# A change to a kernel

A Trainium2 kernel in raw Bass. Each change is traced through the code before it is run; then its result is given, and at the end why.

## The inputs

The reference program's inputs, by name, type and shape:

~~~text
x: float32 [4, 512, 512]
ctx_2048: float32 [4, 512, 512]
mask_Bx1xS2_ff0: float32 [4, 1, 512]
L0_attn_W_in: float32 [512, 1536]
L0_attn_b_in: float32 [1536]
L0_attn_W_out: float32 [512, 512]
L0_attn_b_out: float32 [512]
L0_attn_gamma: float32 [512]
L0_attn_beta: float32 [512]
L0_ffn_W_q: float32 [512, 128]
L0_ffn_keys: float32 [2, 64, 64]
L0_ffn_down_embed: float32 [1024, 512]
L0_ffn_up_embed: float32 [1024, 512]
L0_ffn_gate_w: float32 [512, 2048]
L0_ffn_up_w: float32 [512, 2048]
L0_ffn_down_w: float32 [2048, 512]
~~~

## The kernel

This version passes the check below. Parts that the changes do not touch are left out, as marked.

~~~python
from contextlib import ExitStack
import numpy as np
import concourse.bass as bass
from concourse import mybir
F32 = mybir.dt.float32
F32R = mybir.dt.float32r
BF16 = mybir.dt.bfloat16
I32 = mybir.dt.int32
U32 = mybir.dt.uint32
ALU = mybir.AluOpType
ACT = mybir.ActivationFunctionType
AX = mybir.AxisListType
P = 128
B, S, D = 4, 512, 512
KC = D // P
NT = B * S // P
TB = S // P
ROT = D // 2
F = 2048
GF = 256
GC = GF // P
NG = F // GF
# ... lines 23 to 29 left out
UNITS = NG * TB
# ... lines 31 to 51 left out
        self.eng, self.sem, self.base, self.n = eng, sem, 0, 0
    def did(self, instruction):
        instruction.then_inc(self.sem, 1)
        self.n += 1
        return self.n
    def wait(self, n=None):
        self.eng.wait_ge(self.sem, self.base + (self.n if n is None else n))
def decoder_layer(nc, x, ctx, mask, w_in, b_in, w_out, b_out, gamma, beta, w_q, keys, down_embed, up_embed,
# ... lines 60 to 63 left out
    out_tiles = out.rearrange("b s d -> (b s) d").rearrange("(b k p h) d -> b k p (h d)", b=B, k=2, p=P)
# ... lines 65 to 71 left out
    with ExitStack() as whole:
        def sem(name):
            return whole.enter_context(nc.semaphore(name))
        def keep(name, shape, dt):
            return whole.enter_context(nc.sbuf_tensor(name, shape, dt))
        gu = [whole.enter_context(nc.psum_tensor(f"gu{i}", [P, 512], F32)) for i in range(4)]
        ob = [whole.enter_context(nc.psum_tensor(f"ob{i}", [P, 512], F32)) for i in range(4)]
        xall = keep("xall", [P, NT * D], F32)
# ... lines 80 to 118 left out
        with ExitStack() as first:
            def sb(name, shape, dt):
                return first.enter_context(nc.sbuf_tensor(name, shape, dt))
# ... lines 122 to 180 left out
            def tile(j):
                return xall[:, j * D:(j + 1) * D]
# ... lines 183 to 225 left out
            def _(pool):
# ... lines 227 to 233 left out
                def x_rstd(p):
                    b, first, count = X_PARTS[p]
                    cols = slice(b * TB + first, b * TB + first + count)
                    pool.wait_ge(var_ready, p + 1)
                    nc.gpsimd.tensor_tensor(rstd[:, cols], var_eps[:, cols], neg_half[:, 0:count], ALU.pow).then_inc(rstd_ready, 1)
                def add_bias(b):
# ... lines 240 to 242 left out
                    nc.gpsimd.dma_start(xall[:, b * TB * D:(b + 1) * TB * D].rearrange("p (t n) -> p t n", t=TB), half_bo[:].unsqueeze(1).broadcast_to([P, TB, D]),
                                        accum_op=ALU.add).then_inc(xb_in, 16)
                def weight(b, i):
# ... lines 246 to 251 left out
                    nc.gpsimd.tensor_tensor(wgt[:, i % 2], rnorm[:, i % 2, 0:1], rnorm[:, i % 2, 1:2], ALU.mult).then_inc(wgt_ready, 1)
                def add_products(b, i):
# ... lines 254 to 256 left out
                    nc.gpsimd.dma_start(totals[b % 2][:], prod[:, i % 2], accum_op=ALU.add).then_inc(total_in, 16)
                def mix_total(b):
# ... lines 259 to 264 left out
                    nc.gpsimd.tensor_tensor(plain.rearrange("p (n t) -> p n t", t=2), plain.rearrange("p (n t) -> p n t", t=2),
                                            apart.rearrange("p (n t) -> p n t", t=2)[:, :, ::-1], ALU.add).then_inc(total_mixed, 1)
# ... lines 267 to 292 left out
                def minus_mean2(cols):
                    nc.gpsimd.tensor_scalar(minus_m2[:, cols], mv2[:, cols, 0], -1.0, None, ALU.mult).then_inc(minus_ready, 1)
                def last_z_rstd(cols):
                    nc.gpsimd.tensor_tensor(rstd2[:, cols], var2[:, cols], neg_half[:, cols], ALU.pow).then_inc(rstd2_ready, 1)
# ... lines 297 to 310 left out
            def _(act):
# ... lines 312 to 347 left out
                def query(b, c):
# ... lines 349 to 354 left out
                    nc.scalar.activation(qT[:, c], ob[2 + c % 2][:], ACT.Identity, bias=b_q[:, c:c + 1]).then_inc(qt_out, 1)
# ... lines 356 to 428 left out
                act.wait_ge(kv_mm, NT)
# ... lines 430 to 445 left out
                def high_down():
                    act.wait_ge(w_in_s[0], 32)
                    act.wait_ge(qt_mm, KC * B)
                    nc.scalar.activation(down_s[0][0], w_stage[0].rearrange("p (c n) -> p c n", c=GC), ACT.Copy).then_inc(whi_done, 1)
# ... lines 450 to 457 left out
            def _(dve):
# ... lines 459 to 462 left out
                def x_variance(p):
# ... lines 464 to 469 left out
                    nc.vector.tensor_scalar(var_eps[:, a:a + count], mv[:, a:a + count, 1], LN_EPS, None, ALU.add).then_inc(var_ready, 1)
# ... lines 471 to 475 left out
                def normalise(p):
# ... lines 477 to 480 left out
                    for i in range(first, first + count):
                        j = TB * b + i
                        nc.vector.tensor_scalar(xhat[:, i], tile(j), mv[:, j, 0:1], rstd[:, j:j + 1], ALU.subtract, ALU.mult).then_inc(xhat_done, 1)
                def low_w(c):
                    dve.wait_ge(w_hi_done, c + 1)
                    nc.vector.tensor_tensor(w_lo[:, c, D:3 * D], w_stage_of(c), w_hi[:, c, D:3 * D].bitcast(F32), ALU.subtract).then_inc(w_lo_done, 1)
                def low_wq():
                    dve.wait_ge(wq_hi_done, 1)
                    nc.vector.tensor_tensor(w_lo[:, :, 0:D], qT[:], w_hi[:, :, 0:D].bitcast(F32), ALU.subtract).then_inc(wq_lo_done, 1)
                def low_wo():
                    dve.wait_ge(wo_hi_done, 1)
                    nc.vector.tensor_tensor(wo_lo[:].rearrange("p c n -> p (c n)"), stage[0][:], wo_hi[:].rearrange("p c n -> p (c n)").bitcast(F32), ALU.subtract).then_inc(wo_lo_done, 1)
                def low(p, c):
                    cols = part_cols(p)
                    dve.wait_ge(hi_done, KC * p + c + 1)
                    nc.vector.tensor_tensor(xn_lo[:, c, cols], xs[:, c % 2, cols], xn_hi[:, c, cols].bitcast(F32), ALU.subtract).then_inc(lo_done, 1)
# ... lines 497 to 499 left out
                def ctx_quantise(n):
# ... lines 501 to 504 left out
                    nc.vector.scalar_tensor_tensor(ctx_q[:, b * KC * D:(b + 1) * KC * D], stage[0][:].bitcast(BF16)[:, 0:KC * D], ROUND_SUBNORMAL, stage[1][:], ALU.max, ALU.subtract).then_inc(c_quant, 1)
                def largest(amax):
                    nc.vector.tensor_reduce(amax1[:, 0:1], amax, AX.X, ALU.max).then_inc(amax_t, 1)
                def scale_row():
# ... lines 509 to 515 left out
                    nc.vector.tensor_scalar(arow[0:1, 0:1], arow[0:1, 2:3], FP8_MAX, None, ALU.mult).then_inc(arow_done, 1)
                def scale_all():
                    dve.wait_ge(amax_b, 2)
                    nc.vector.tensor_copy(scale_c[:], ob[1][:, 2 * P:2 * P + 2]).then_inc(scale_done, 1)
                def diagonal():
                    dve.wait_ge(amax_t, 2)
                    dve.wait_ge(sq_done, 2 * NT)
                    nc.vector.tensor_scalar(on_diag, ident[:], amax1[:, 0:1], 1.0 / FP8_MAX, ALU.mult, ALU.mult).then_inc(diag_done, 1)
# ... lines 524 to 528 left out
                def add_kv_bias(b, i):
# ... lines 530 to 535 left out
                    nc.vector.tensor_tensor(kv[:, i % 2, 1], gu[2 * (i % 2) + 1][:], b_kv[:, D:2 * D], ALU.add).then_inc(kv_out, 1)
                def products(b, i):
# ... lines 538 to 561 left out
                    nc.vector.tensor_tensor(rotated, rotated, sinp, ALU.add).then_inc(prod_done, 1)
                def last_total():
                    dve.wait_ge(total_in, 16 * (3 * LAST + 2))
                    dve.wait_ge(prod_done, NT)
# ... lines 566 to 574 left out
                    nc.vector.tensor_tensor(plain.rearrange("p (n t) -> p n t", t=2), plain.rearrange("p (n t) -> p n t", t=2),
                                            apart.rearrange("p (n t) -> p n t", t=2)[:, :, ::-1], ALU.add).then_inc(total_mixed, 1)
                def multiplier(b):
                    dve.wait_ge(asum_mm, b + 1)
                    nc.vector.tensor_scalar(amul[:], ob[0][:, 0:KC], 0.5, 0.5, ALU.mult, ALU.add).then_inc(amul_done, 1)
                def low_y(b, c):
# ... lines 581 to 583 left out
                    nc.vector.scalar_tensor_tensor(y_lo[:, c], qT[:, c], amul[:, c:c + 1], y_hi[:, c].bitcast(F32), ALU.mult, ALU.subtract).then_inc(ylo_done, 1)
                def residual(b, i):
# ... lines 586 to 588 left out
                    nc.vector.scalar_tensor_tensor(tile(j), tile(j), 2.0, att_bank(b, i)[:], ALU.mult, ALU.add).then_inc(z_done, 1)
                    dve.wait_ge(z_done, j + 1)
                    own.did(nc.vector.bn_stats(stat6[:, i], tile(j)))
                def variance(tiles):
# ... lines 593 to 597 left out
                    nc.vector.tensor_scalar(var2[:, a:e], mv2[:, a:e, 1], LN_EPS, None, ALU.add).then_inc(var2_ready, 1)
# ... lines 599 to 612 left out
                def shift_last():
                    j = TB * LAST + TB - 1
                    nc.vector.tensor_scalar(tile(j), tile(j), mv2[:, TB - 1, 0:1], None, ALU.subtract).then_inc(x1_shifted, 1)
                    dve.wait_ge(x1_shifted, 1)
                    largest_x1(j)
                def low_ffn(s, part):
                    dve.wait_ge(whi_done, s + 1)
                    nc.vector.tensor_tensor(part[1], w_stage[s].rearrange("p (c n) -> p c n", c=KC), part[0].bitcast(F32), ALU.subtract).then_inc(wlo_done, 1)
# ... lines 621 to 640 left out
                for b in range(B):
# ... lines 642 to 653 left out
                    if b == 0:
                        dve.wait_ge(hb_in, 16)
                        nc.vector.tensor_scalar(half_bo[:], half_bo[:], 0.5, None, ALU.mult).then_inc(half_done, 1)
# ... lines 657 to 747 left out
                dve.wait_ge(x1_done, NT)
                own.did(nc.vector.tensor_tensor(amax_x[:, TB * LAST:NT], amax_x[:, TB * LAST:NT], rstd2[:], ALU.mult))
                own.wait()
                dve.wait_ge(x1_done, NT)
# ... lines 752 to 757 left out
            def _(pe):
# ... lines 759 to 762 left out
                def gather_largest():
                    pe.wait_ge(xs_done, KC * (part_of(2) + 1))
                    pe.wait_ge(amax_t, 1)
                    nc.tensor.transpose(ob[1][0:1, P:2 * P], amax1[:, 0:1], ident[:]).then_inc(amax_b, 1)
                def spread():
                    pe.wait_ge(arow_done, 1)
                    nc.tensor.matmul(ob[1][:, 2 * P:2 * P + 2], ones_row, arow[0:1, 0:2], start=True, stop=True).then_inc(amax_b, 1)
                def largest_everywhere():
                    pe.wait_ge(ones_ready, 1)
                    pe.wait_ge(diag_done, 1)
                    nc.tensor.matmul(ob[2][:, 0:P], ones_sq, on_diag, start=True, stop=True).then_inc(amax_b, 1)
                def transposes(p, c):
# ... lines 775 to 781 left out
                    for i in range(first, first + count):
                        if c == 0:
                            pe.wait_ge(xhat_done, TB * b + i + 1)
                        last = nc.tensor.transpose(x_bank(p, c)[:, i * P:(i + 1) * P], xhat[:, i, c * P:(c + 1) * P], ident[:])
                    last.then_inc(xt_mm, 1)
                def part_of_tile(b, i):
                    return part_of(b) if b else i // 2
                def key_value_high(b, i, k):
# ... lines 790 to 793 left out
                    cols = slice(i * P, (i + 1) * P)
# ... lines 795 to 799 left out
                def key_value_low(b, i, k):
                    pe.wait_ge(lo_done, KC * part_of_tile(b, i) + k + 1)
                    cols = slice(i * P, (i + 1) * P)
                    for n in range(2):
                        last = nc.tensor.matmul(gu[2 * (i % 2) + n][:], xn_lo[:, k, cols], w_hi[:, k, (1 + n) * D:(2 + n) * D], start=False, stop=(k == KC - 1))
                    if k == KC - 1:
                        last.then_inc(kv_mm, 1)
# ... lines 807 to 817 left out
                def token_sums(b, chunks):
# ... lines 819 to 821 left out
                    for c in chunks:
                        halved = 0 if c * P < ROT else 1
                        last = nc.tensor.matmul(ob[0][:, c:c + 1], totals[b % 2][:, c * P:(c + 1) * P], sum_cols[:, halved:halved + 1], start=(c == 0), stop=(c == KC - 1), skip_group_check=True)
                    if c == KC - 1:
                        last.then_inc(asum_mm, 1)
                def query(b, c, sums=None):
# ... lines 828 to 837 left out
                    for k in range(KC):
                        if sums is not None and k == KC - 1:
                            token_sums(sums, range(KC))
                        last = three(ob[2 + c % 2][:], w_hi[:, k, c * P:(c + 1) * P], w_lo[:, k, c * P:(c + 1) * P], xn_hi[:, k], xn_lo[:, k], k == 0, k == KC - 1)
                    last.then_inc(qt_mm, 1)
                def attention(b, i):
# ... lines 844 to 856 left out
                    ts = slice(i * P, (i + 1) * P)
                    if i == 0:
# ... lines 859 to 862 left out
                        for k in range(KC):
                            pe.wait_ge(ylo_done, KC * b + k + 1)
                            last = nc.tensor.matmul(att_bank(b, i)[:], y_lo[:, k, ts], wo_hi[:, k], start=False, stop=(k == KC - 1))
                    else:
                        for k in range(KC):
                            last = three(att_bank(b, i)[:], y_hi[:, k, ts], y_lo[:, k, ts], wo_hi[:, k], wo_lo[:, k], k == 0, k == KC - 1)
                    last.then_inc(att_mm, 1)
# ... lines 870 to 892 left out
                for b in range(B):
# ... lines 894 to 906 left out
                    if b == LAST:
                        break
# ... lines 909 to 934 left out
                for i in range(TB):
                    pe.wait_ge(kv_out, NT - 1 + i // 2)
                    for c in range(KC):
                        last = nc.tensor.transpose(gu[i][:, c * P:(c + 1) * P], xall[:, i * D + c * P:i * D + (c + 1) * P], ident[:])
                    last.then_inc(x1t_mm, 1)
                for i in range(TB):
                    attention(LAST, i)
                def keep_running(count):
                    for _ in range(count):
                        nc.tensor.transpose(ob[3][:, 0:P], ident[:], ident[:])
                pe.wait_ge(z_done, NT - 2)
                keep_running(16)
                pe.wait_ge(z_done, NT)
                keep_running(8)
                pe.wait_ge(x1_done, NT - 1)
# ... lines 950 to 952 left out
        with ExitStack() as second:
            def sb(name, shape, dt):
                return second.enter_context(nc.sbuf_tensor(name, shape, dt))
            x2_hi = sb("x2_hi", [P, KC, NT * P], F32R)
            x2_lo = sb("x2_lo", [P, KC, NT * P], F32R)
            wq_s = [down_s[1][h][:, 0, :].rearrange("p (c n) -> p c n", c=KC) for h in range(2)]
            mid = [sb(f"mid{c}", [P, 512], F32) for c in range(GC)]
            h_hi = sb("h_hi", [P, GC, 512], F32R)
            h_lo = sb("h_lo", [P, GC, 512], F32R)
# ... lines 962 to 968 left out
            best = sb("best", [P, NT, TOPK], F32)
            pick = sb("pick", [P, NT, TOPK], F32)
            prob = sb("prob", [P, NT, TOPK + 1], F32)
            pick_i = sb("pick_i", [P, NT, TOPK], I32)
            row_i = [sb(f"row_i{i}", [P, TOPK], I32) for i in range(2)]
            denom = sb("denom", [P, NT], F32)
# ... lines 975 to 977 left out
            stat6b = sb("stat6b", [P, 2, TB, 6], F32)
            mv3 = sb("mv3", [P, 2, TB, 2], F32)
            var3 = sb("var3", [P, 2, TB], F32)
            rstd3 = sb("rstd3", [P, 2, TB], F32)
# ... lines 982 to 990 left out
            m_q = [half[:, i * D:(i + 1) * D] for half in (scratch[:, 7 * D:8 * D].bitcast(BF16), x2_tok[0][:].bitcast(BF16)) for i in range(2)]
            x_q = scratch[:, 4 * D:6 * D].bitcast(BF16).rearrange("p (t c n) -> p t c n", t=TB, c=KC)
            ctx_f32 = ctx_q[:].bitcast(F32)
            qT = ctx_f32[:, 0:NT * P]
            routing = ctx_f32[:, NT * P:2 * NT * P].rearrange("p (b k s h n) -> p b k s h n", b=B, k=2, s=2, h=2)
            pairs = scratch[:, 0:TB * NK].rearrange("p (t a b) -> p t a b", t=TB, a=TOPK)
            chosen = scratch[:, TB * NK:2 * TB * NK].rearrange("p (t a b) -> p t a b", t=TB, a=TOPK)
            at_u = scratch[:, 2 * TB * NK:2 * TB * NK + 3 * TB * TOPK].bitcast(U32).rearrange("p (w t a) -> p w t a", w=3, t=TB)
            at_f = scratch[:, 3 * TB * NK:3 * TB * NK + 2 * TB * TOPK].rearrange("p (w t a) -> p w t a", w=2, t=TB)
            sel_f = scratch[:, 4 * TB * NK:4 * TB * NK + 4 * TB * TOPK].rearrange("p (w t a) -> p w t a", w=4, t=TB)
            rows = [ctx_f32[:, k * 2 * D:(k + 1) * 2 * D] for k in range(4)] + [scratch[:, k * 2 * D:(k + 1) * 2 * D] for k in range(4)]
            h_end = [w[:, 2 * (NG % 2), D:3 * D].rearrange("p (c n) -> p c n", c=GC) for w in (w_hi, w_lo)]
            def h_of(n):
                return h_end if n == UNITS - 1 else (h_hi, h_lo)
            key_in, x2_out, row_in, x2_in = sem("key_in"), [sem(f"x2_out{b}") for b in range(B)], sem("row_in"), [sem("x2_in0"), sem("x2_in1")]
            y_scaled, y_done, q_done, cross_mm, z2_done, v3_ready, r3_ready, x2_done, x2t_mm, h2_done, l2_done = (
                sem(n) for n in ("y_scaled", "y_done", "q_done", "cross_mm", "z2_done", "v3_ready", "r3_ready", "x2_done", "x2t_mm", "h2_done", "l2_done"))
            gate_mm, up_mm, silu_done, mid_done, hhi_done, hlo_done, down_mm, acc_done = (
                sem(n) for n in ("gate_mm", "up_mm", "silu_done", "mid_done", "hhi_done", "hlo_done", "down_mm", "acc_done"))
# ... lines 1010 to 1016 stand in the diff
            block = second.enter_context(nc.Block())
            def tile(j):
                return xall[:, bass.ds(j * D, D)]
            def x1t_bank(b, i):
                return i if b < 2 else i % 2
            def x2t_bank(b, i):
                return (gu if b else ob)[i]
            def load_index(g, r):
                return 3 * g + r + 1 if g else r
            PICKS = [(t, k) for t in range(NT) for k in range(TOPK + 1)]
            N_SLOTS = 3 * (EXPERT_UNITS[1] - EXPERT_UNITS[0])
            def dots_before(n, s):
                slot = 3 * (n - EXPERT_UNITS[0]) + s
                return len(PICKS) * min(max(slot, 0), N_SLOTS) // N_SLOTS
# ... lines 1031 to 1037 left out
            def _(sp):
                def load(m, g, r):
# ... lines 1040 to 1042 left out
                    half, done = w_stage[m % 2], w_in_s[m % 2]
                    if r == 3:
                        sp.dma_start(half[:, 0:KC * P].rearrange("p (c n) -> p c n", c=KC), w_q_v).then_inc(done, 16)
                    elif r == 2:
                        sp.dma_start(half.rearrange("p (c n) -> p c n", c=GC), down_v[:, g]).then_inc(done, 16)
                    else:
                        sp.dma_start(half.rearrange("p (c n) -> p c n", c=KC), (gate_v, up_v)[r][:, :, g * GF:(g + 1) * GF]).then_inc(done, 16)
                def store_x2(b):
                    sp.wait_ge(x2_done, TB * (b + 1))
                    sp.dma_start(x2_dram[:, b * TB * D:(b + 1) * TB * D], xall[:, b * TB * D:(b + 1) * TB * D]).then_inc(x2_out[b], 16)
# ... lines 1053 to 1057 left out
                for half in range(2):
                    for s in range(2):
                        sp.dma_start(key_sb[half * DQ:(half + 1) * DQ, s, half], keys[s]).then_inc(key_in, 16)
# ... lines 1061 to 1082 left out
                waiting += [(unit_of_dot((TOPK + 1) * (t - 1) - 1), 1, t, 0) for t in range(2, NT)]
# ... lines 1084 to 1088 left out
                def store_pair(b, k):
                    sp.wait_ge(y_out, TB * b + 2 * k + 2)
                    j = TB * b + 2 * k
                    sp.dma_start(out_tiles[b, k], xall[:, j * D:(j + 2) * D]).then_inc(stored, 16)
                def store_tile(b, i):
                    j = TB * b + i
                    sp.dma_start(out_tiles[b, i // 2][:, (i % 2) * D:(i % 2 + 1) * D], xall[:, j * D:(j + 1) * D]).then_inc(stored, 16)
                for b in range(B - 2):
                    for k in range(2):
                        store_pair(b, k)
                store_pair(B - 2, 0)
                for i in range(2, TB):
                    sp.wait_ge(y_out, TB * (B - 2) + i + 1)
                    store_tile(B - 2, i)
# ... lines 1103 to 1112 stand in the diff
                return ap if r == 2 else ap.rearrange("p c n -> p (c n)")
            def stage_of(r, slot):
                if r == 2:
                    return w_stage[slot].rearrange("p (c n) -> p c n", c=GC)
                return w_stage[slot][:, 0:KC * P] if r == 3 else w_stage[slot]
            @block.gpsimd
            def _(pool):
                own = Steps(pool, s_psteps)
                own.base, own.n = 0, TB * B + 2 * (B - 1)
                def low_w(m, g_set, r, slot):
                    pool.wait_ge(whi_done, m + 1)
                    hi, lo = parts(g_set, r)
                    nc.gpsimd.tensor_tensor(flat(lo, r), stage_of(r, slot), flat(hi, r).bitcast(F32), ALU.subtract).then_inc(wlo_done, 1)
                def low_h(n, c):
                    pool.wait_ge(hhi_done, GC * n + c + 1)
                    hi, lo = h_of(n)
                    nc.gpsimd.tensor_tensor(lo[:, c], mid[c][:], hi[:, c].bitcast(F32), ALU.subtract).then_inc(hlo_done, 1)
# ... lines 1130 to 1133 left out
                def power_pair(k):
                    pool.wait_ge(v3_ready, k + 1)
                    cols = slice(2 * k, 2 * k + 2)
                    nc.gpsimd.tensor_tensor(rstd2[:, cols], var2[:, cols], neg_half[:, cols], ALU.pow).then_inc(r3_ready, 1)
                def gather(t, k):
# ... lines 1139 to 1142 left out
                    nc.gpsimd.indirect_dma_start(rows[k], None, table_dram[:, :], bass.IndirectOffsetOnAxis(ap=row_i[t % 2][:, k:k + 1], axis=0),
# ... lines 1144 to 1172 left out
                def final_power(b):
                    pool.wait_ge(var_out, b + 1)
                    nc.gpsimd.tensor_tensor(rstd3[:, b % 2], var3[:, b % 2], neg_half[:, 0:TB], ALU.pow).then_inc(rstd_out, 1)
                def follow(n, s):
                    for t, k in PICKS[sums_before(n, s):sums_before(*next_slot(n, s))]:
                        if k < TOPK and t + 1 < NT:
                            gather(t + 1, k)
                last = (B - 1) % 2
                def late_rstd(i):
                    parity, cols = (B - 2 + i // TB) % 2, slice(i % TB, i % TB + 1)
                    pool.wait_ge(squared_late, i + 1)
                    nc.gpsimd.tensor_scalar(var3[:, parity, cols], late_square[:, i:i + 1], 1.0 / D, LN_EPS, ALU.mult, ALU.add).then_inc(pool_late, 1)
                    pool.wait_ge(pool_late, i + 1)
                    nc.gpsimd.tensor_tensor(rstd3[:, parity, cols], var3[:, parity, cols], neg_half[:, cols], ALU.pow).then_inc(rstd_out, 1)
                for n in range(BODY, UNITS):
                    follow(n, 0)
                    low_h(n, 0)
                    if n == UNITS - 1:
# ... lines 1191 to 1197 left out
                    if UNITS - TB < n < UNITS - 1:
                        final_power(n - (UNITS - TB) - 1)
                    follow(n, 2)
                def late_shifts(i):
                    pool.wait_ge(rstd_out, B - 2 + i + 1)
                    nc.gpsimd.tensor_tensor(late_shift[:, i:i + 1], late_minus[:, i:i + 1], rstd3[:, last, i % TB:i % TB + 1], ALU.mult).then_inc(shift_done, 1)
# ... lines 1204 to 1210 left out
                pool.wait_ge(var_out, B - 1)
                nc.gpsimd.tensor_tensor(rstd3[:, last, 3:4], var3[:, last, 3:4], neg_half[:, 3:4], ALU.pow).then_inc(rstd_out, 1)
            @block.scalar
            def _(act):
                def high_w(m, g, g_set, r, slot):
# ... lines 1216 to 1219 left out
                    elif r == 2:
                        act.wait_ge(down_mm, TB * TB * (g - 1))
                    else:
                        act.wait_ge(up_mm, GC * TB * (g - 1))
                    hi = parts(g_set, r)[0]
                    nc.scalar.activation(flat(hi, r), stage_of(r, slot), ACT.Copy).then_inc(whi_done, 1)
                def scale_y(b, i):
# ... lines 1227 to 1230 left out
                    nc.scalar.activation(y_q[i], gu[x1t_bank(b, i)][:], ACT.Copy, scale=scale_x[:, 0:1]).then_inc(y_scaled, 1)
# ... lines 1232 to 1248 left out
                def silu(n, c):
                    act.wait_ge(gate_mm, GC * n + c + 1)
                    if n:
                        act.wait_ge(hlo_done, GC * (n - 1) + c + 1)
                    nc.scalar.activation(mid[c][:], gu[2 * c][:], ACT.Silu).then_inc(silu_done, 1)
                def high_h(n, c):
                    act.wait_ge(mid_done, GC * n + c + 1)
                    if n and n < UNITS - 1:
                        act.wait_ge(down_mm, TB * n)
# ... lines 1258 to 1296 left out
                for b in range(B):
                    act.wait_ge(query_mm, b + 1)
                    nc.scalar.activation(qT[:, b * S:(b + 1) * S].rearrange("p (k m o) -> p k o m", k=2, o=2), gu[b][:].rearrange("p (k o m) -> p k o m", k=2, o=2),
# ... lines 1300 to 1303 left out
                for b in range(B):
                    act.wait_ge(route_mm, b + 1)
                    nc.scalar.activation(routing[:, b].rearrange("p k s h n -> p (k s h n)"), gu[b][:], ACT.Copy).then_inc(route_out, 1)
# ... lines 1307 to 1326 left out
                def late_normalise(i):
                    j = TB * (B - 2) + i
                    act.wait_ge(shift_done, i - TB + 1)
                    nc.scalar.activation(tile(j), tile(j), ACT.Identity, bias=late_shift[:, i:i + 1],
                                         scale=rstd3[:, (B - 1) % 2, i % TB:i % TB + 1]).then_inc(y_act, 1)
                silu(BODY, 0)
                for n in range(BODY, UNITS):
                    experts(n, 0)
                    if n == UNITS - 1:
                        high_h(n, 0)
                        late_deviation(0)
                        late_deviation(1)
                    silu(n, 1)
                    experts(n, 1)
                    if n < UNITS - 1:
                        high_h(n, 0)
                    high_h(n, 1)
                    if n % TB and n // TB + 1 < NG:
                        g, r = n // TB + 1, n % TB - 1
                        m = load_index(g, r)
                        high_w(m, g, g % 2, r, m % 2)
                    if n + 1 < UNITS:
                        silu(n + 1, 0)
                    experts(n, 2)
                for i in range(2, TB + 2):
                    late_deviation(i)
# ... lines 1353 to 1358 stand in the diff
                own.base, own.n = 0, first_steps[0]
                def raise_y(b, i):
                    dve.wait_ge(y_done, TB * b + i + 1)
                    if b and i == 0:
                        dve.wait_ge(cross_mm, TB * b)
                    return own.did(nc.vector.scalar_tensor_tensor(y_q[i], m_q[i], ROUND_SUBNORMAL, y_q[i], ALU.max, ALU.add))
                def lower_y(i, raised):
                    own.wait(raised)
                    nc.vector.scalar_tensor_tensor(x_q[:, i].rearrange("p c n -> p (c n)"), m_q[i], ROUND_SUBNORMAL, y_q[i], ALU.max, ALU.subtract).then_inc(q_done, 1)
                def quantise(b, tiles):
                    for i in tiles:
                        lower_y(i, raise_y(b, i))
                def residual(b, tiles):
                    for i in tiles:
# ... lines 1373 to 1375 left out
                        nc.vector.scalar_tensor_tensor(tile(j), ob[i][:], unscale[:], tile(j), ALU.mult, ALU.add).then_inc(z2_done, 1)
                        dve.wait_ge(z2_done, j - TB + 1)
                        own.did(nc.vector.bn_stats(stat6[:, i], tile(j)))
                def variance():
                    own.wait()
                    for i in range(TB):
                        own.did(nc.vector.bn_aggr(mv2[:, i], stat6[:, i]))
                    own.wait()
                    nc.vector.tensor_scalar(var2[:], mv2[:, :, 1], LN_EPS, None, ALU.add).then_inc(v3_ready, 1)
                def first_residual(i):
                    dve.wait_ge(cross_mm, i + 1)
                    dve.wait_ge(xm_in[0], 16)
                    own.did(nc.vector.scalar_tensor_tensor(tile(i), ob[i][:], unscale[:], tile(i), ALU.mult, ALU.add, accum_out=z_sum[:, i:i + 1]))
                    own.wait()
                    nc.vector.tensor_scalar(z_minus[:, i:i + 1], z_sum[:, i:i + 1], -1.0 / D, None, ALU.mult).then_inc(minus_first, 1)
                def first_variance(k):
                    cols = slice(2 * k, 2 * k + 2)
                    dve.wait_ge(squared, 2 * k + 2)
                    nc.vector.tensor_scalar(var2[:, cols], z_square[:, cols], 1.0 / D, LN_EPS, ALU.mult, ALU.add).then_inc(v3_ready, 1)
                def first_normalise(i):
                    dve.wait_ge(r3_ready, i // 2 + 1)
                    nc.vector.tensor_scalar(tile(i), tile(i), z_minus[:, i:i + 1], rstd2[:, i:i + 1], ALU.add, ALU.mult).then_inc(x2_done, 1)
                def normalise(b):
                    dve.wait_ge(r3_ready, b + 2)
                    for i in range(TB):
                        nc.vector.tensor_scalar(tile(TB * b + i), tile(TB * b + i), mv2[:, i, 0:1], rstd2[:, i:i + 1], ALU.subtract, ALU.mult).then_inc(x2_done, 1)
                def low_x2(b, tiles=range(TB)):
                    for i in tiles:
                        j = TB * b + i
                        dve.wait_ge(h2_done, j + 1)
                        nc.vector.tensor_tensor(x2_lo[:, :, j * P:(j + 1) * P], x2t_bank(b, i)[:].rearrange("p (c t) -> p c t", c=KC), x2_hi[:, :, j * P:(j + 1) * P].bitcast(F32), ALU.subtract).then_inc(l2_done, 1)
                def first_low_w(m, r, slot):
                    dve.wait_ge(whi_done, m + 1)
                    hi, lo = parts(0, r)
                    nc.vector.tensor_tensor(flat(lo, r), stage_of(r, slot), flat(hi, r).bitcast(F32), ALU.subtract).then_inc(wlo_done, 1)
                def middle(n, c):
                    dve.wait_ge(silu_done, GC * n + c + 1)
                    dve.wait_ge(up_mm, GC * n + c + 1)
                    nc.vector.tensor_tensor(mid[c][:], gu[2 * c + 1][:], mid[c][:], ALU.mult).then_inc(mid_done, 1)
                def accumulate(n, tb, first=False, tiles=range(TB)):
# ... lines 1416 to 1419 left out
                    for i in tiles:
                        dve.wait_ge(down_mm, TB * n + i + 1)
                        nc.vector.tensor_tensor(tile(TB * tb + i), ob[i][:], tile(TB * tb + i), ALU.add).then_inc(acc_done, 1)
                def route(g):
                    ts = slice(TB * g, TB * g + TB)
# ... lines 1425 to 1432 left out
                    own.did(nc.vector.tensor_tensor(pairs, route8[:, :, 0].unsqueeze(3).broadcast_to([P, TB, TOPK, TOPK]),
                                                    route8[:, :, 1].unsqueeze(2).broadcast_to([P, TB, TOPK, TOPK]), ALU.add))
# ... lines 1435 to 1450 left out
                    for s in range(2):
                        own.did(nc.vector.tensor_tensor(chosen, at_f[:, s].unsqueeze(3).broadcast_to(wide), iota8[:].unsqueeze(1).unsqueeze(1).broadcast_to(wide), ALU.is_equal))
                        own.wait()
                        own.did(nc.vector.tensor_tensor(chosen, chosen, sel_f[:, s].unsqueeze(2).broadcast_to(wide), ALU.mult))
                        own.wait()
                        own.did(nc.vector.tensor_reduce(sel_f[:, 2 + s], chosen, AX.X, ALU.add))
                        own.wait()
                    own.did(nc.vector.scalar_tensor_tensor(pick[:, ts], sel_f[:, 2], float(NK), sel_f[:, 3], ALU.mult, ALU.add))
                    own.did(nc.vector.tensor_tensor(prob[:, ts, 0:TOPK], best[:, ts], best[:, ts, 0:1].broadcast_to([P, TB, TOPK]), ALU.subtract))
# ... lines 1460 to 1495 left out
                def add_expert(pos):
# ... lines 1497 to 1501 left out
                    nc.vector.scalar_tensor_tensor(tile(t), row[:, D:2 * D], coef[:, t % 2, k:k + 1], tile(t), ALU.mult, ALU.add).then_inc(pick_done, 1)
# ... lines 1503 to 1565 left out
                def add_down(unit, i):
                    dve.wait_ge(down_mm, TB * unit + i + 1)
                    j = TB * (unit % TB) + i
                    nc.vector.tensor_tensor(tile(j), ob[i][:], tile(j), ALU.add).then_inc(acc_done, 1)
                def final_stats(b, i):
                    dve.wait_ge(acc_done, TB * (UNITS - TB + b) + i + 1)
                    own.did(nc.vector.bn_stats(stat6b[:, b % 2, i], tile(TB * b + i)))
                def add_with_sum(i):
                    n = TB * (UNITS - 2) + i
                    dve.wait_ge(down_mm, n + 1)
                    j = TB * (B - 2) + i
                    nc.vector.scalar_tensor_tensor(tile(j), ob[i % TB][:], 1.0, tile(j), ALU.mult, ALU.add, accum_out=late_sum[:, i:i + 1]).then_inc(acc_done, 1)
                    dve.wait_ge(acc_done, n + 1)
                    nc.vector.tensor_scalar(late_minus[:, i:i + 1], late_sum[:, i:i + 1], -1.0 / D, None, ALU.mult).then_inc(minus_done, 1)
                def late_normalise(i):
                    dve.wait_ge(rstd_out, B - 2 + i + 1)
                    j = TB * (B - 2) + i
                    nc.vector.tensor_scalar(tile(j), tile(j), late_minus[:, i:i + 1], rstd3[:, (B - 2 + i // TB) % 2, i % TB:i % TB + 1], ALU.add, ALU.mult).then_inc(y_out, 1)
                def final_variance(b):
                    own.wait()
                    for i in range(TB):
                        own.did(nc.vector.bn_aggr(mv3[:, b % 2, i], stat6b[:, b % 2, i]))
                    own.wait()
                    nc.vector.tensor_scalar(var3[:, b % 2], mv3[:, b % 2, :, 1], LN_EPS, None, ALU.add).then_inc(var_out, 1)
                def final_normalise(b):
                    dve.wait_ge(rstd_out, b + 1)
                    for i in range(TB):
                        nc.vector.tensor_scalar(tile(TB * b + i), tile(TB * b + i), mv3[:, b % 2, i, 0:1], rstd3[:, b % 2, i:i + 1], ALU.subtract, ALU.mult).then_inc(y_out, 1)
                for n in range(BODY, UNITS):
                    middle(n, 0)
                    experts(n, 0)
                    if n > UNITS - TB + 1:
                        final_normalise(n - (UNITS - TB) - 2)
                    if n == UNITS - 1:
# ... lines 1600 to 1603 left out
                    middle(n, 1)
                    experts(n, 1)
                    dve.wait_ge(acc_done, TB * (n - 1))
                    if sums_before(n, 2):
                        dve.wait_ge(pick_done, sums_before(n, 2))
                    for i in range(TB):
                        if n == UNITS - 1:
                            if i >= 2:
                                add_with_sum(i)
                        else:
                            add_down(n - 1, i)
                            if n > UNITS - TB:
                                final_stats(n - (UNITS - TB) - 1, i)
                    if UNITS - TB < n < UNITS - 1:
# ... lines 1618 to 1641 stand in the diff
            @block.tensor
            def _(pe):
                def three(dst, lhs, rhs, start, stop):
                    nc.tensor.matmul(dst, lhs[0], rhs[0], start=start, stop=False)
                    nc.tensor.matmul(dst, lhs[0], rhs[1], start=False, stop=False)
                    return nc.tensor.matmul(dst, lhs[1], rhs[0], start=False, stop=stop)
                def x2_transposes(b, free, tiles=range(TB)):
                    for i in tiles:
                        free(i)
                        pe.wait_ge(x2_done, TB * b + i + 1)
                        for c in range(KC):
                            j = TB * b + i
                            last = nc.tensor.transpose(x2t_bank(b, i)[:, c * P:(c + 1) * P], xall[:, j * D + c * P:j * D + (c + 1) * P], ident[:])
                        last.then_inc(x2t_mm, 1)
                def transposes(b, tiles, bank, count, free):
                    for i in tiles:
                        free(i)
                        for c in range(KC):
                            j = TB * b + i
                            last = nc.tensor.transpose(gu[bank(i)][:, c * P:(c + 1) * P], xall[:, j * D + c * P:j * D + (c + 1) * P], ident[:])
                        last.then_inc(count, 1)
                def cross(b, free, tiles=range(TB)):
                    for i in tiles:
                        free(i)
                        pe.wait_ge(q_done, TB * b + i + 1)
                        for c in range(KC):
                            last = nc.tensor.matmul(ob[i][:], x_q[:, i, c], ctx_q[:, (b * KC + c) * D:(b * KC + c + 1) * D], start=(c == 0), stop=(c == KC - 1))
                        last.then_inc(cross_mm, 1)
                def gate_up(n, g_set, tb, c, w_loads, between=None, up_free=None):
                    cols = slice(tb * S, (tb + 1) * S)
                    fs = slice(c * P, (c + 1) * P)
                    if w_loads is not None:
                        pe.wait_ge(wlo_done, w_loads - 1)
                    if n < TB - 1 and c == 0:
                        pe.wait_ge(h2_done, TB * (n + 1))
                        pe.wait_ge(l2_done, TB * n + 1)
                        for k in range(KC):
                            for h in range(2):
                                nc.tensor.matmul(gu[0][:], gate_s[g_set][h][:, k, fs], x2_hi[:, k, cols], start=(k == 0 and h == 0), stop=False)
                        pe.wait_ge(l2_done, TB * (n + 1))
                        for k in range(KC):
                            last = nc.tensor.matmul(gu[0][:], gate_s[g_set][0][:, k, fs], x2_lo[:, k, cols], start=False, stop=(k == KC - 1))
                    else:
                        for k in range(KC):
                            last = three(gu[2 * c][:], [w[:, k, fs] for w in gate_s[g_set]], (x2_hi[:, k, cols], x2_lo[:, k, cols]), k == 0, k == KC - 1)
                    last.then_inc(gate_mm, 1)
# ... lines 1688 to 1693 left out
                    for k in range(KC):
                        last = three(gu[2 * c + 1][:], [w[:, k, fs] for w in up_s[g_set]], (x2_hi[:, k, cols], x2_lo[:, k, cols]), k == 0, k == KC - 1)
                    last.then_inc(up_mm, 1)
                def half_cols(half):
                    return slice(half * S // 2, (half + 1) * S // 2)
                def high_half(half, c, r):
                    pe.wait_ge(wlo_done, r + 1)
                    pe.wait_ge(h2_done, TB // 2 * (half + 1))
                    if half == 0:
                        pe.wait_ge(y_scaled, TB + 2 * c + r + 1)
                    w, cols, fs = (gate_s, up_s)[r][0], half_cols(half), slice(c * P, (c + 1) * P)
                    for k in range(KC):
                        for h in range(2):
                            nc.tensor.matmul(gu[2 * c + r][:, cols], w[h][:, k, fs], x2_hi[:, k, cols], start=(half == 0 and k == 0 and h == 0), stop=False, skip_group_check=True)
                def low_half(half, c, r):
                    pe.wait_ge(l2_done, TB // 2 * (half + 1))
                    w, cols, fs = (gate_s, up_s)[r][0], half_cols(half), slice(c * P, (c + 1) * P)
                    for k in range(KC):
                        last = nc.tensor.matmul(gu[2 * c + r][:, cols], w[0][:, k, fs], x2_lo[:, k, cols], start=False, stop=(half == 1 and k == KC - 1), skip_group_check=True)
                    if half:
                        last.then_inc((gate_mm, up_mm)[r], 1)
                def down(n, g_set, w_loads, free, tiles=range(TB)):
                    pe.wait_ge(hhi_done, GC * n + GC)
                    if w_loads is not None:
                        pe.wait_ge(wlo_done, w_loads)
                    h, (w_high, w_low) = h_of(n), down_s[g_set]
# ... lines 1720 to 1725 stand in the diff
                        if i == 0:
                            pe.wait_ge(hlo_done, GC * n + GC)
                        for c in range(GC):
                            last = nc.tensor.matmul(ob[i][:], h[1][:, c, ts], w_high[:, c], start=False, stop=(c == GC - 1))
                        last.then_inc(down_mm, 1)
                def down_early(n, c, free):
                    pe.wait_ge(hhi_done, GC * n + c + 1)
                    if n == 0 and c == 0:
                        pe.wait_ge(wlo_done, 3)
                    h, (w_high, w_low) = h_of(n), down_s[0]
                    for i in range(TB):
                        free(i)
                        ts = slice(i * P, (i + 1) * P)
                        nc.tensor.matmul(ob[i][:], h[0][:, c, ts], w_high[:, c], start=(c == 0), stop=False)
                        nc.tensor.matmul(ob[i][:], h[0][:, c, ts], w_low[:, c], start=False, stop=False)
                        if i == 0:
                            pe.wait_ge(hlo_done, GC * n + c + 1)
                        last = nc.tensor.matmul(ob[i][:], h[1][:, c, ts], w_high[:, c], start=False, stop=(c == GC - 1))
                        if c == GC - 1:
                            last.then_inc(down_mm, 1)
# ... lines 1746 to 1753 left out
                def first_half_free(n):
                    return lambda i: pe.wait_ge(mid_done, GC * n + 1)
                def x2_bank_free(n):
                    def free(i):
                        if i >= 2:
                            pe.wait_ge(mid_done, GC * n + 2)
                        elif n + 2 < TB:
                            pe.wait_ge(y_done, TB * (n + 2) + 3 + i)
                        else:
                            pe.wait_ge(mid_done, GC * n + 1)
# ... lines 1764 to 1768 left out
                keep_running(ob[3], 5)
# ... lines 1770 to 1773 left out
                for i in range(2):
                    pe.wait_ge(minus_first, i + 1)
                    keep_running(ob[3], 6)
# ... lines 1777 to 1802 left out
                for n in range(1, TB - 1):
                    gate_up(n, 0, n, 0, None)
                    cross(n + 1, freed(acc_done, TB * (n - 1)))
# ... lines 1806 to 1814 left out
                for b in range(B):
                    pe.wait_ge(l2_done, 3 * TB + b + 1)
                    for k in range(KC):
                        last = three(gu[b][:], [w[:, k] for w in wq_s], (x2_hi[:, k, b * S:(b + 1) * S], x2_lo[:, k, b * S:(b + 1) * S]), k == 0, k == KC - 1)
                    last.then_inc(query_mm, 1)
                for c in range(GC):
# ... lines 1821 to 1824 left out
                for b in range(B):
                    pe.wait_ge(mid_done, 3 * GC + b // 2 + 1)
                    for k in range(2):
                        for s in range(2):
                            at = s * (NT * P // 2) + (2 * b + k) * P
                            last = nc.tensor.matmul(gu[b][:, (2 * k + s) * P:(2 * k + s + 1) * P], qT[:, at:at + P], key_sb[:, s].rearrange("p h n -> p (h n)"),
                                                    start=True, stop=True, skip_group_check=True)
                    last.then_inc(route_mm, 1)
                for n in range(TB, UNITS):
                    g, tb = n // TB, n % TB
                    g_done = (n - 1) // TB
                    for c in range(GC):
# ... lines 1837 to 1840 left out
                        else:
                            pe.wait_ge(silu_done, GC * (n - 1) + c + 1)
# ... lines 1843 to 1865 left out
~~~

## The check

Each version is built for the chip and then run in the instruction-level simulator with its race detector on. The run must end, and the outputs must be finite and agree with the reference within bounds. A version can fail by a data race, a semaphore race, a deadlock, NaN or inf, wrong values, a read of memory that it has not written, or a refusal by the build. The simulator fills memory that was never written with NaN and refuses most reads of bytes that still belong to an earlier tile. The race detector takes semaphore waits and drains, with what follows from them, as order. Queue order serves between TensorE's matmuls and transposes, except in the row-tile case below; on another engine it does not order a compute instruction's write after an earlier compute instruction's read, whatever the distance. It also counts as data races, when nothing orders them, two engines on one PSUM bank and 32-partition quadrant, reads included; two matmuls from different row tiles of one tiling mode into one bank and quadrant; and two Pool instructions in which different Q7 cores both read or both write the same 16 partitions, the cores being counted from each operand's start partition. A wait on an engine's compute instruction covers its earlier compute instructions. Most reads of SBUF or PSUM bytes last written under another tensor's name are refused, padding included.

## Change 1, to the kernel above

~~~diff
--- before.py
+++ after.py
@@ -1010,7 +1010,7 @@
             query_mm, query_out, route_mm, route_out, soft_in, exp_done = (sem(n) for n in ("query_mm", "query_out", "route_mm", "route_out", "soft_in", "exp_done"))
             idx_ready, row_got, dot_done, gate_done, coef_done, pick_done = sem("idx_ready"), [sem(f"row_got{k}") for k in range(TOPK)], sem("dot_done"), sem("gate_done"), sem("coef_done"), sem("pick_done")
             key_zero, rows_clear = sem("key_zero"), sem("rows_clear")
-            var_out, rstd_out, y_out, stored = sem("var_out"), sem("rstd_out"), sem("y_out"), sem("stored")
+            var_out, rstd_out, y_out, stored, stored_last = sem("var_out"), sem("rstd_out"), sem("y_out"), sem("stored"), sem("stored_last")
             minus_first, squared = sem("minus_first"), sem("squared")
             minus_done, squared_late, shift_done, y_act = sem("minus_done"), sem("squared_late"), sem("shift_done"), sem("y_act")
             pool_late = sem("pool_late")
@@ -1103,10 +1103,12 @@
                 for i in range(2):
                     sp.wait_ge(y_act, i + 1)
                     store_tile(B - 1, i)
-                for i in range(2, TB):
-                    sp.wait_ge(y_out, TB * (B - 1) + i - 1)
-                    store_tile(B - 1, i)
+                sp.wait_ge(y_out, TB * (B - 1) + 1)
+                store_tile(B - 1, 2)
+                sp.wait_ge(y_out, TB * (B - 1) + 2)
+                sp.dma_start(out_tiles[B - 1, 1][:, D:D + D // 2], xall[:, (NT - 1) * D:(NT - 1) * D + D // 2]).then_inc(stored, 16)
                 sp.wait_ge(stored, 16 * (2 * (B - 2) + 1 + 2 + TB))
+                sp.wait_ge(stored_last, 16)
             def parts(g_set, r):
                 return (gate_s[g_set], up_s[g_set], down_s[g_set], wq_s)[r]
             def flat(ap, r):
@@ -1353,6 +1355,8 @@
                 late_normalise(TB)
                 late_deviation(TB + 2)
                 late_normalise(TB + 1)
+                act.wait_ge(y_out, TB * (B - 1) + 3)
+                act.dma_start(out_tiles[B - 1, 1][:, D + D // 2:2 * D], xall[:, NT * D - D // 2:NT * D]).then_inc(stored_last, 16)
             @block.vector
             def _(dve):
                 own = Steps(dve, s_steps)
@@ -1618,24 +1622,31 @@
                         final_variance(n - (UNITS - TB) - 1)
                     dve.wait_ge(acc_done, TB * n)
                     experts(n, 2)
+                def half_tile(half):
+                    return xall[:, bass.ds((NT - 1) * D + half * D // 2, D // 2)]
+                def add_last(half):
+                    dve.wait_ge(down_mm, TB * UNITS + half)
+                    nc.vector.tensor_tensor(half_tile(half), ob[TB - 1][:, half * D // 2:(half + 1) * D // 2], half_tile(half), ALU.add).then_inc(acc_done, 1)
+                    dve.wait_ge(acc_done, TB * UNITS + half)
+                    own.did(nc.vector.bn_stats(stat6b[:, (B - 1) % 2, 2 + half], half_tile(half)))
                 def last_variance():
                     parity, i = (B - 1) % 2, TB - 1
                     own.wait()
-                    own.did(nc.vector.bn_aggr(mv3[:, parity, i], stat6b[:, parity, i]))
+                    own.did(nc.vector.bn_aggr(mv3[:, parity, i], stat6b[:, parity, 2:4].rearrange("p a b -> p (a b)")))
                     own.wait()
                     nc.vector.tensor_scalar(var3[:, parity, i:i + 1], mv3[:, parity, i:i + 1, 1], LN_EPS, None, ALU.add).then_inc(var_out, 1)
                 def last_normalise():
                     parity, i = (B - 1) % 2, TB - 1
-                    j = TB * (B - 1) + i
                     dve.wait_ge(rstd_out, B - 2 + TB + TB)
-                    nc.vector.tensor_scalar(tile(j), tile(j), mv3[:, parity, i, 0:1], rstd3[:, parity, i:i + 1], ALU.subtract, ALU.mult).then_inc(y_out, 1)
+                    for half in range(2):
+                        nc.vector.tensor_scalar(half_tile(half), half_tile(half), mv3[:, parity, i, 0:1], rstd3[:, parity, i:i + 1], ALU.subtract, ALU.mult).then_inc(y_out, 1)
                 add_with_sum(TB)
                 late_normalise(2)
                 add_with_sum(TB + 1)
                 late_normalise(3)
                 add_with_sum(TB + 2)
-                add_down(UNITS - 1, 3)
-                final_stats(B - 1, 3)
+                add_last(0)
+                add_last(1)
                 last_variance()
                 late_normalise(TB + 2)
                 last_normalise()
@@ -1720,6 +1731,16 @@
                     for i in tiles:
                         free(i)
                         ts = slice(i * P, (i + 1) * P)
+                        if n == UNITS - 1 and i == TB - 1:
+                            for half in range(2):
+                                cols = slice(half * D // 2, (half + 1) * D // 2)
+                                for c in range(GC):
+                                    nc.tensor.matmul(ob[i][:, cols], h[0][:, c, ts], w_high[:, c, cols], start=(half == 0 and c == 0), stop=False, skip_group_check=True)
+                                    nc.tensor.matmul(ob[i][:, cols], h[0][:, c, ts], w_low[:, c, cols], start=False, stop=False, skip_group_check=True)
+                                for c in range(GC):
+                                    last = nc.tensor.matmul(ob[i][:, cols], h[1][:, c, ts], w_high[:, c, cols], start=False, stop=(half == 1 and c == GC - 1), skip_group_check=True)
+                                last.then_inc(down_mm, 1)
+                            break
                         for c in range(GC):
                             nc.tensor.matmul(ob[i][:], h[0][:, c, ts], w_high[:, c], start=(c == 0), stop=False)
                             nc.tensor.matmul(ob[i][:], h[0][:, c, ts], w_low[:, c], start=False, stop=False)
~~~

### Trace

1. The hunks, in order.
- Names: `stored_last` is a new semaphore.
- SP: the loop over tiles 2 and 3 of batch 3 becomes `store_tile(B - 1, 2)` plus a half-row store of tile 15 on `stored`, then a wait for `stored_last` 16.
- ACT: a wait for `y_out` 15, then a DMA of the other half of tile 15 on `stored_last`.
- DVE: `half_tile` and `add_last` replace `add_down(UNITS - 1, 3)` and `final_stats(B - 1, 3)`. `bn_aggr` reads `stat6b[:, 1, 2:4]`. `last_normalise` makes two half-tile instructions, each incrementing `y_out`.
- PE: in `down`, for the last unit and tile 3, `ob[3]` is filled in two column halves, each ending in a `down_mm` increment.

2. Constants. B=4, S=512, P=128 give TB=4 and NT=16. F=2048 and GF=256 give NG=8 and GC=2. UNITS = 32, so TB*UNITS = 128. D//2 = 256.

3. Do SP's new waits close? `stored` is awaited at 16*(4+1+2+4) = 16*11. The increments are four pairs of batches 0 and 1, one pair of batch 2, two tiles of batch 2, two ACT-normalised tiles, tile 14 and the half tile: 4+1+2+2+1+1 = 11. The other half has its own semaphore with one DMA, which reaches 16. Both counts agree, and the DMAs on `stored` are awaited only at their sum.

4. Does `y_out` reach 15, and in the order meant? The DVE increments are 8 for batches 0 and 1, four for batch 2 (`late_normalise` 0 to 3, of which 0 and 1 fall in omitted lines but are needed by SP's unchanged waits for 11 and 12), then `late_normalise(TB + 2)` gives 13. The two halves give 14 and 15. SP waits 13 for tile 14, then 14 for `xall[:, 15*D : 15*D + 256]`. ACT waits 15 for `xall[:, 16*D - 256 : 16*D]`. One engine makes all the increments, so each value names its instruction. The stored columns 0 to 255 and 256 to 511 match the two halves of `out_tiles[3, 1][:, D:2*D]`.

5. Can ACT's wait form a cycle? It is issued after `late_normalise(TB + 1)`, the last of the printed ACT work. `last_normalise` needs `rstd_out` 10, which Pool gives after `var_out`. ACT's `late_deviation(TB + 2)`, which `late_normalise(TB + 2)` depends on, is already ahead of the new wait. No instruction behind the wait feeds it. A DMA from ACT is a hardware-generated one, plain and without cast, so it is legal there.

6. The statistics. `bn_stats(stat6b[:, 1, 2 + half], half_tile(half))` fills slots 2 and 3 with 256 elements each, and `bn_aggr` takes `[P, 12]`, two groups of equal count. Slot 2 with parity 1 held batch 1's statistics: `final_variance(1)` has `own.wait()` after its `bn_aggr`, so that read is complete before the rewrite. `last_variance` begins with `own.wait()`, covering both new `bn_stats`. Nothing unwritten is read.

7. The accumulation flags. Half 0 starts with `start=True` at c=0 only. That clears the written-bits of all of bank `ob[3]` on the four quadrants. Half 0 then sets bits for columns 0 to 255. Half 1 begins with `start=False` on columns whose bits are clear, so its first matmul overwrites and the rest add. This is the idiom of one `first_mm` per bank that the Trainium skill allows on its PSUM page for disjoint columns. The values are right as far as PE is concerned.

8. The `down_mm` counts. After 31 units it is 124. Tiles 0, 1 and 2 of unit 31 bring it to 127. Half 0's final matmul makes it 128 and half 1's makes it 129. DVE's `add_last(0)` waits for 128 + 0, and `add_last(1)` waits for 129. `add_with_sum(TB + 2)` waits for 4*30 + 6 + 1 = 127, consistent. `acc_done` is 127 after it, then 128 and 129, as `add_last` waits.

9. What does PE do while `add_last(0)` runs? PE's order is:
- half 0: four matmuls into `ob[3][:, 0:256]` with `h[0]`, two with `h[1]`, then `last.then_inc(down_mm, 1)` to 128;
- half 1: the same six matmuls into `ob[3][:, 256:512]`, then 129.

Between the two halves there is no `pe.wait_ge`. `free(i)` is called once, before `for half in range(2)`. The half loop holds nothing but matmuls and the increment.

DVE meanwhile, at `down_mm` 128, issues `tensor_tensor(half_tile(0), ob[3][:, 0:256], half_tile(0), ALU.add)`. This reads bank `ob[3]` on all 128 partitions.

10. Does the column split keep them apart? `ob{i}` is `[P, 512]` F32, which is 2048 bytes per partition: exactly one bank. Columns 0 to 255 and 256 to 511 are two ends of the same bank. The matmul output spans 128 partitions, all four quadrants, and so does the read. The Trainium skill's PSUM page states that a TensorE write and a VectorE read on one bank and quadrant collide even at disjoint columns, and that semaphores must guard by bank and quadrant, not by address. The check counts such a pair as a data race.

11. Could something else order the pair? To be ordered, the read must follow 129 or half 1 must follow the read's `acc_done` 128. `add_last(0)` waits only for 128; the earlier DVE waits are at most 127 on `down_mm`. The later `add_last(1)` waits for 129, but it stands after the first read. On PE no wait on `acc_done` 128 exists in the printed half loop. DVE may be late through `late_normalise(3)`, but lateness is not a semaphore. The suspicion stands: the DVE read of half 0 and the PE writes of half 1 are unordered in one bank, all quadrants.

12. The remaining places. `add_last(1)` waits for 129, after all writes of `ob[3]`. The in-place half-tile writes and the `bn_stats` behind them are separated by `dve.wait_ge(acc_done, ...)`. `last_normalise` waits for `rstd_out` 10, which follows `var_out` and hence both `bn_stats` and `bn_aggr`. The calls of `down` for unit 31 are in omitted lines, but 128 and 129 can only come from the new branch, so it must run for the counts to work.

13. Weighing. Counts, stores, statistics and flags close. The one fault found is the bank shared by PE's second half and DVE's read of the first half, unordered on every schedule because the increment to 128 precedes the six matmuls of half 1 with no wait between. The forecast is a data race report of the PSUM bank kind, on `ob3`.

Verdict before the run: it fails with a data race (chance of passing: 4 in 100).

### Result

The version failed with a data race.

~~~text
PsumBankConflict: PSUM bank conflict (core 0): DVE READ(ob3) and the earlier PE WRITE(ob3) both use PSUM bank 7, partitions 0-31, and nothing orders them: the earlier instruction is PE instruction #3534 and engine DVE is only synchronized with PE instructions through #3528.
Prior Instruction I-9643 :  PE Matmult out=[dt.float32@ob3_set+256:[[512, 128], [1, 256]]] in=[dt.float32r@w_hi_set+4864:[[6144, 128], [1, 256]], dt.float32r@w_lo_set+1408:[[6144, 128], [1, 128]]] start_tensor_calc=False stop_tensor_calc=True tile_size=(128, 128) tile_position=(0, 0)  update:S[down_mm]++1
Current Instruction I-6564 : DVE TensorTensor wait:S[down_mm]>=128 out=[dt.float32@xall_set+7680:[[8192, 128], [1, 256]]] in=[dt.float32@ob3_set:[[512, 128], [1, 256]], dt.float32@xall_set+7680:[[8192, 128], [1, 256]]] op=AluOpType.add  update:S[acc_done]++1
~~~

## Trying a fix

Step 11 found it: PE #3534 is half 1's final matmul, writing `ob3_set+256`, while `add_last(0)`, waiting only for `down_mm` 128, knows PE through #3528, six matmuls earlier. Bank 7 is shared. Moving half 1 to `ob[0]`, after `acc_done` 125, keeps the overlap.

~~~diff
--- before.py
+++ after.py
@@ -1627,5 +1627,5 @@
                 def add_last(half):
                     dve.wait_ge(down_mm, TB * UNITS + half)
-                    nc.vector.tensor_tensor(half_tile(half), ob[TB - 1][:, half * D // 2:(half + 1) * D // 2], half_tile(half), ALU.add).then_inc(acc_done, 1)
+                    nc.vector.tensor_tensor(half_tile(half), ob[(TB - 1 + half) % TB][:, half * D // 2:(half + 1) * D // 2], half_tile(half), ALU.add).then_inc(acc_done, 1)
                     dve.wait_ge(acc_done, TB * UNITS + half)
                     own.did(nc.vector.bn_stats(stat6b[:, (B - 1) % 2, 2 + half], half_tile(half)))
@@ -1735,9 +1735,12 @@
                             for half in range(2):
                                 cols = slice(half * D // 2, (half + 1) * D // 2)
+                                bank = ob[(i + half) % TB]
+                                if half:
+                                    pe.wait_ge(acc_done, TB * (UNITS - 1) + 1)
                                 for c in range(GC):
-                                    nc.tensor.matmul(ob[i][:, cols], h[0][:, c, ts], w_high[:, c, cols], start=(half == 0 and c == 0), stop=False, skip_group_check=True)
-                                    nc.tensor.matmul(ob[i][:, cols], h[0][:, c, ts], w_low[:, c, cols], start=False, stop=False, skip_group_check=True)
+                                    nc.tensor.matmul(bank[:, cols], h[0][:, c, ts], w_high[:, c, cols], start=(c == 0), stop=False, skip_group_check=True)
+                                    nc.tensor.matmul(bank[:, cols], h[0][:, c, ts], w_low[:, c, cols], start=False, stop=False, skip_group_check=True)
                                 for c in range(GC):
-                                    last = nc.tensor.matmul(ob[i][:, cols], h[1][:, c, ts], w_high[:, c, cols], start=False, stop=(half == 1 and c == GC - 1), skip_group_check=True)
+                                    last = nc.tensor.matmul(bank[:, cols], h[1][:, c, ts], w_high[:, c, cols], start=False, stop=(c == GC - 1), skip_group_check=True)
                                 last.then_inc(down_mm, 1)
                             break
~~~

Half 0 stays in `ob[3]`; half 1 starts its own group in `ob[0]`, whose last printed read, `add_with_sum(TB)`, raises `acc_done` to 125. That read needs only `down_mm` 125, so the new PE wait should close no cycle. `add_last(1)` reads `ob[0]` after 129. The remaining risk is a left-out late user of `ob[0]`, or a second fault hidden behind the first; neither looks likely. Chance of passing: 86 in 100.

The patched version passed the check.

The run confirms that with the halves in `ob[3]` and `ob[0]` the check passes; the patched version was not run on a chip. The patch cures the fault and keeps both half tiles and the overlap of `add_last(0)` with half 1. It gives up a free start for half 1, which now waits for `add_with_sum(TB)` to empty `ob[0]`. That left-out lines make no late use of `ob[0]` was a guess. The separate start flags were not tested alone.

## Why change 1 failed

The deciding rule comes from the check's statement and the Trainium skill's PSUM page: TensorE and VectorE on one bank and quadrant conflict whatever the columns, unless something orders them. Before the change, `add_down(UNITS - 1, 3)` waited for 128 when that count marked the end of every write to the tile's bank. Splitting the tile made 128 mean only its first half.

A chip would be exposed too: the same page measured `PSUM_COLLISION` and wrong read data for such overlapping accesses, disjoint columns included. This kernel on a chip was not run.

The trace in hindsight. The forecast was right. Steps 9 to 11 decided it and hold.

Recounted: `stored` 4+1+2+2+1+1 = 11; `down_mm` 124, 127, 128, 129; six matmuls per half; `y_out` 8+4+1+2 = 15.

Step 4 rests on left-out lines for `late_normalise` 0 and 1, and step 12 for the call of `down`. The patched version keeps the change's stores, statistics and counts, and its pass supports those closures. It does not test step 7's single start flag, since the patch gives each half its own.

To carry over. When a matmul output is split by columns so that VectorE or ScalarE can read one part while TensorE writes another, check that the parts lie in different PSUM banks: a wait for one part's count does not order the read against the writes of another part in the same bank and quadrant.
